# A change to a kernel

A Trainium2 kernel in raw Bass. Each change is traced through the code before it is run; then its result is given, and at the end why.

## The inputs

From the reference program:

~~~python
kernel_name = 'mk_prb_d1_jaxref_r8_654f49'
~~~

The reference program's inputs, by name, type and shape:

~~~text
L0_attn_x: float32 [2, 1024, 128]
L0_attn_Wq: float32 [128, 128]
L0_attn_Wk: float32 [128, 128]
L0_attn_Wv: float32 [128, 128]
L0_attn_Wo: float32 [128, 128]
L0_attn_lambda_q1: float32 [8]
L0_attn_lambda_k1: float32 [8]
L0_attn_lambda_q2: float32 [8]
L0_attn_lambda_k2: float32 [8]
L0_ffn_W1: float32 [128, 32]
L0_ffn_b1: float32 [32]
L0_ffn_W2: float32 [32, 8]
L0_ffn_b2: float32 [8]
L0_ffn_Wa: float32 [8, 128, 512]
L0_ffn_Wb: float32 [8, 512, 128]
~~~

## The kernel

This version passes the check below. Parts that the changes do not touch are left out, as marked.

~~~python
from contextlib import ExitStack
import math
import numpy as np
import concourse.bass as bass
from concourse import mybir
ALU = mybir.AluOpType
ACT = mybir.ActivationFunctionType
F32 = mybir.dt.float32
F32R = mybir.dt.float32r
I32 = mybir.dt.int32
AX = mybir.AxisListType
P = 128
BATCH, SEQ = 2, 1024
TOKENS = BATCH * SEQ
TILES = TOKENS // P
TB = SEQ // P
BANK = 512
CHUNKS = TOKENS // BANK
CB = SEQ // BANK
HEADS, SUBHEADS, DQ, DV = 8, 16, 8, 16
# ... lines 21 to 25 left out
QUAD = 32
GJ = P // QUAD
GB = SUBHEADS // GJ
GROUPS = BATCH * GB
PROD_ROWS = 3 * DQ
MAX_ROW = PROD_ROWS
ZONES, TOP_K, FF, ROUTER = 8, 3, 512, 32
FC = FF // P
PICKS = TOP_K * BATCH
UZ = CB * FC
UNITS = PICKS * UZ
H_LEAD = 3
H_BUFS = 4
# ... lines 39 to 46 left out
KQ_OWN, KQ_BUFS = 3, 5
LEAD_BANKS = 3
LEAD = UNITS * LEAD_BANKS // GJ
SLOTS = 2 * ALL_UNITS + 2 * GROUPS
MAX_STEPS = 116
# ... lines 52 to 58 stand in the diff
def half_slot(hx):
    return min(33 * hx + 44, SLOTS - 1)
def lead_slots(n):
    return [divmod(x, GJ) for x in range(n * LEAD_BANKS, (n + 1) * LEAD_BANKS)]
def lead_ring(t, k):
# ... lines 64 to 70 stand in the diff
        extra = (t % 8 == 2 and t > 2) + (t == QUADS - 1)
        for k in range(GJ + extra):
# ... lines 73 to 79 left out
def last_lead_slot(banks, steps=UNITS):
    t, k = lead_slots(steps - 1)[-1]
    return max(x for x in range(quad_slot(t) + k + 1) if SLOT_BANK[x] in banks)
# ... lines 83 to 86 left out
HEADS_AT = (MAX_STEPS + 4, MAX_STEPS + 5, ALL_STEPS - 3)
PLACE = (0, 2, 1, 3)
# ... lines 89 to 101 stand in the diff
        ps = ctx.enter_context(nc.psum_tensor("ps", [P, 8, BANK], F32))
        base = (nc.sbuf_base + 31) // 32 * 32
        ctx.enter_context(nc.sbuf_tensor("arena", [P, ARENA // 4], F32))
        def region(start, *parts):
            at, made = start, []
            for name, shape, dt in parts:
                made.append(nc.alloc_sbuf_tensor_at(name, shape, dt, offset=base + at))
# ... lines 109 to 115 stand in the diff
            ("V", [P, GROUPS * TB * 2 * QUAD], F32),
            ("xnH", [P, TOKENS], F32R), ("xnL", [P, TOKENS], F32R),
            ("Q", [P, KQ_OWN, SEQ], F32R), ("K", [P, KQ_OWN, SEQ], F32R),
            ("lam_in", [DQ, 4], F32), ("w1_in", [P, ROUTER], F32), ("b1_in", [ROUTER, 1], F32),
            ("w2_in", [ROUTER, ZONES], F32), ("b2_in", [1, ZONES], F32), ("eps", [P, 1], F32),
            ("stats", [P, TILES, 6], F32), ("mv", [P, TILES, 2], F32), ("rstd", [P, TILES], F32), ("shift", [P, TILES], F32),
# ... lines 122 to 128 stand in the diff
            ("tab", [P, 4, SEQ], F32),
            ("rope", [P, 2, BANK], F32))
# ... lines 131 to 138 stand in the diff
            ("wb_f", [P, 2, FF], F32), ("wbH", [P, 2, FF], F32R), ("wbL", [P, 2, FF], F32R),
            ("h", [P, HF_BUFS, BANK], F32), ("hH", [P, H_BUFS, BANK], F32R), ("hL", [P, H_BUFS, BANK], F32R),
# ... lines 141 to 145 left out
        assert r3b <= r3 and max(r4, r4b) <= ARENA, (ARENA, r1, r2, r3, r4, r4b)
        V = V1[:].rearrange("p (g t h d) -> p g t h d", g=GROUPS, t=TB, h=2)
# ... lines 148 to 153 stand in the diff
        k_scr = nc.dram_tensor("k_scr", (GROUPS, P, SEQ), F32, kind="Internal").ap()
        q_scr = nc.dram_tensor("q_scr", (GROUPS, P, SEQ), F32, kind="Internal").ap()
# ... lines 156 to 162 stand in the diff
            sem("scr_out"), sem("fill_out"), sem("qmax_in"), sem("out_done"))
        kq_in = [sem(f"kq_in{i}") for i in range(KQ_BUFS)]
        sp_waited, pool_waited = sem("sp_waited"), sem("pool_waited")
        fills, fills2 = sem("fills"), sem("fills2")
        zeros_done, warm, mv_done, sd_done, shift_done, xn_done, xa_done = sem("zeros_done"), sem("warm"), sem("mv_done"), sem("sd_done"), sem("shift_done"), sem("xn_done"), sem("xa_done")
        xt_done, xh_done, xl_done, id_done = sem("xt_done"), sem("xh_done"), sem("xl_done"), sem("id_done")
        wh_done, w_split = sem("wh_done"), sem("w_split")
        proj_done, rot_done, rope_done, ropeh_done, ropel_done = (
            sem("proj_done"), sem("rot_done"), sem("rope_done"), sem("ropeh_done"), sem("ropel_done"))
        v_done, v_out = sem("v_done"), sem("v_out")
        vt_ps, vt_done = sem("vt_ps"), sem("vt_done")
        pool_ps, pool_done, hid_ps, hid_sb, logit_ps, negl, expl, wsel, wb_ps, wbc_done = (
# ... lines 175 to 180 stand in the diff
        wbh_done, wb_split, h_done, hl_done = sem("wbh_done"), sem("wb_split"), sem("h_done"), sem("hl_done")
        g1_done, gelu_done, hs_free, z_out = sem("g1_done"), sem("gelu_done"), sem("hs_free"), sem("z_out")
        slot_made = [sem(f"made{j}") for j in range(GJ)]
        half_made, slot_read, neg_f_done, neg_high, neg_done = (
            sem("half_made"), sem("slot_read"), sem("neg_f_done"), sem("neg_high"), sem("neg_done"))
# ... lines 186 to 189 left out
        heads_ps, sq_done, ss_done, std_done, rcp_done, rms_done, an_done, ant_done, o_ps, o_done = (
            sem("heads_ps"), sem("sq_done"), sem("ss_done"), sem("std_done"), sem("rcp_done"), sem("rms_done"),
            sem("an_done"), sem("ant_done"), sem("o_ps"), sem("o_done"))
        block = ctx.enter_context(nc.Block())
        @block.sync
        def _(sp):
# ... lines 196 to 202 stand in the diff
                for half in range(2):
                    sp.dma_start(scr[half * GB:(half + 1) * GB].rearrange("g (j s r) t -> (g j) s r t", j=GJ, r=DQ)[:, 3],
                                 source).then_inc(fill_out, 16)
            sp.wait_ge(fills2, 1)
            fill_rows(k_scr, V1[:, 0:SEQ])
            sp.wait_ge(zeros_done, 1)
# ... lines 209 to 220 stand in the diff
            def raw_load(e, zone):
                sp.sem_inc(sp_waited, 1)
                sp.dma_start(wa_raw[:, e % 2, :], wa[zone]).then_inc(raw_in[e % 2], 16)
                sp.dma_start(wb_raw[:, e % 2, :], wb[zone]).then_inc(raw_in[e % 2], 16)
            def raw_next(e):
                sp.wait_ge(wa_split, e + 1)
                sp.sem_inc(sp_waited, 1)
                sp.wait_ge(wb_done, e + 1)
                raw_load(e + 2, zones[e + 2])
            def kq_load(i):
                sp.sem_inc(sp_waited, 1)
                sp.dma_start(Ks[i % KQ_BUFS].bitcast(F32), k_scr[i]).then_inc(kq_in[i % KQ_BUFS], 16)
                sp.dma_start(Qs[i % KQ_BUFS].bitcast(F32), q_scr[i]).then_inc(kq_in[i % KQ_BUFS], 16)
            def max_rows(hx):
                i, half = hx // 2, hx % 2
                sp.wait_ge(slot_read, half_slot(hx) + 1)
                for part, row in ((max_hl[0:16], MAX_ROW), (max_hl[16:32], MAX_ROW + 1)):
                    dst = Qs[i % KQ_BUFS][row:P:QUAD, half * BANK:(half + 1) * BANK].bitcast(F32)
# ... lines 239 to 266 stand in the diff
            sp.wait_ge(g1_done, UNITS)
            sp.sem_inc(sp_waited, 1)
            for i in range(KQ_OWN, KQ_BUFS):
# ... lines 270 to 285 left out
        def _(pool):
            nc.gpsimd.memset(eps[:], EPS).then_inc(fills, 1)
            nc.gpsimd.memset(V1[:], 1.0).then_inc(fills2, 1)
            pool.wait_ge(wh_done, 1)
# ... lines 290 to 300 stand in the diff
            def rope_add(m):
                pool.wait_ge(rot_done, 2 * (m + 1))
                if m >= 2:
# ... lines 304 to 323 stand in the diff
            def wb_zone_low(e):
                par = e % 2
                pool.wait_ge(wbh_done, e + 1)
                nc.gpsimd.tensor_tensor(wbL[:, par, :], wb_f[:, par, :], wbH[:, par, :], ALU.subtract).then_inc(wb_split, 1)
# ... lines 328 to 336 left out
            def h_low(n):
                pool.wait_ge(gelu_done, n + 1)
                pool.sem_inc(pool_waited, 1)
                pool.wait_ge(hs_free, n + 1)
# ... lines 341 to 363 stand in the diff
                if n % UZ == 5 and e < PICKS:
                    wb_zone_low(e)
# ... lines 366 to 391 left out
                    shares_of_rows(s // TB - 1)
        @block.scalar
# ... lines 394 to 399 stand in the diff
            nc.scalar.activation(lt[:, 7:8], eps[:], ACT.Sqrt).then_inc(warm, 1)
            act.wait_ge(w_arr, 16)
            nc.scalar.activation(wH[:], w_in[:], ACT.Copy).then_inc(wh_done, 1)
            def root(b):
                act.wait_ge(mv_done, TB * (b + 1))
                nc.scalar.activation(rstd[:, b * TB:(b + 1) * TB], mv[:, b * TB:(b + 1) * TB, 1], ACT.Sqrt,
                                     bias=eps[:, 0:1]).then_inc(sd_done, 1)
            def normal(b):
                act.wait_ge(shift_done, b + 1)
                for n in range(b * TB + FC, (b + 1) * TB):
                    nc.scalar.activation(XN[:, n, :], X[:, n, :], ACT.Identity, scale=rstd[:, n:n + 1],
                                         bias=shift[:, n:n + 1]).then_inc(xa_done, 1)
            def xn_high(c):
# ... lines 413 to 471 stand in the diff
                    act.wait_ge(hl_done, n + 1 - HF_BUFS)
                nc.scalar.activation(h[:, n % HF_BUFS, :], ps[:, 6 + n % 2, :], ACT.Gelu_apprx_tanh).then_inc(h_done, 1)
                act.wait_ge(hs_free, n + 1)
                nc.scalar.activation(hH[:, n % H_BUFS, :], ps[:, 6 + n % 2, :], ACT.Gelu_apprx_tanh).then_inc(gelu_done, 1)
            def wb_zone_high(e):
                act.wait_ge(wb_done, e + 1)
                nc.scalar.activation(wbH[:, e % 2, :], wb_f[:, e % 2, :], ACT.Copy).then_inc(wbh_done, 1)
            def sums_copy(c):
                act.wait_ge(hs_free, H_BUFS + sum_steps(c))
                nc.scalar.activation(zT[:, c * BANK:(c + 1) * BANK], ps[:, c, :], ACT.Copy).then_inc(z_out, 1)
# ... lines 482 to 492 stand in the diff
            def exps(n, par):
                for jj in range(2):
# ... lines 495 to 504 left out
            def roots(c, end):
                act.wait_ge(ss_done, end)
                nc.scalar.activation(sd[:, c:end, :], ss[:, c:end, :], ACT.Sqrt, scale=1.0 / DV,
                                     bias=epsc[:, 0:1]).then_inc(std_done, 1)
# ... lines 509 to 528 left out
        def _(dve):
# ... lines 530 to 535 left out
            def statistics(b):
                dve.wait_ge(x_in[b], 16)
                for n in range(b * TB, (b + 1) * TB):
                    last = nc.vector.bn_stats(stats[:, n, :], X[:, n, :])
# ... lines 540 to 543 left out
            def normal(b):
                r, v, t = rstd[:, b * TB:(b + 1) * TB], lnt[:, 0, :], lnt[:, 1, :]
                dve.wait_ge(sd_done, b + 1)
                link(nc.vector.reciprocal(r, r))
                link(nc.vector.tensor_scalar(v, mv[:, b * TB:(b + 1) * TB, 1], EPS, -0.5, ALU.add, ALU.mult))
                link(nc.vector.tensor_tensor(t, r, r, ALU.mult))
                link(nc.vector.tensor_tensor(t, t, v, ALU.mult))
                link(nc.vector.scalar_tensor_tensor(r, t, 1.5, r, ALU.add, ALU.mult))
                nc.vector.scalar_tensor_tensor(shift[:, b * TB:(b + 1) * TB], mv[:, b * TB:(b + 1) * TB, 0], -1.0, r,
                                               ALU.mult, ALU.mult).then_inc(shift_done, 1)
                for n in range(b * TB, b * TB + FC):
                    nc.vector.tensor_scalar(XN[:, n, :], X[:, n, :], mv[:, n, 0:1], rstd[:, n:n + 1],
                                            ALU.subtract, ALU.mult).then_inc(xn_done, 1)
            def xn_low(c):
# ... lines 558 to 569 stand in the diff
                    nc.vector.tensor_tensor(rot[:, m % ROT_BUFS, r, :], ps[:, proj_bank(k), :],
                                            tab[:, 2 * kind + r, c * BANK:(c + 1) * BANK],
                                            ALU.mult).then_inc(rot_done, 1)
            statistics(0)
            moments(0)
            normal(0)
            statistics(1)
# ... lines 577 to 590 stand in the diff
                if e >= 2:
                    dve.wait_ge(hs_free, H_BUFS + UZ * (e - 1))
                w = wbc[:, e:e + 1]
                nc.vector.tensor_scalar(wb_f[:, par, :], wb_raw[:, par, :], w, None, ALU.mult).then_inc(wb_done, 1)
# ... lines 595 to 601 stand in the diff
            eq = rt[:, 128:192].rearrange("b (e j) -> b e j", j=ZONES)
            tri = cst[0:BATCH, C_TRI:C_TRI + 64].rearrange("b (e j) -> b e j", j=ZONES)
# ... lines 604 to 613 left out
            at = rt[:, 64:64 + TOP_K * ZONES].rearrange("b (r e) -> b r e", e=ZONES)
# ... lines 615 to 622 left out
            nc.vector.tensor_scalar(pick[:], rt[:, 35:35 + TOP_K], ZONES - 1.0, None, ALU.min).then_inc(pick_done, 1)
            link(nc.vector.tensor_tensor(both[:, 0], at, rt[:, 16:24].unsqueeze(1).broadcast_to([BATCH, TOP_K, ZONES]),
                                         ALU.mult))
            link(nc.vector.tensor_reduce(rt[:, 32:32 + TOP_K], both[:, 0], AX.X, ALU.add))
            link(nc.vector.tensor_reduce(rt[:, 3:4], rt[:, 32:32 + TOP_K], AX.X, ALU.add))
# ... lines 628 to 641 stand in the diff
                nc.vector.tensor_reduce(part_max[:, tile // FC % 2, j * FC + tile % FC, sh:sh + 1],
                                        ps[:, SLOT_BANK[quad_slot(t) + k], :], AX.X, ALU.max).then_inc(slot_read, 1)
# ... lines 644 to 659 left out
            def lambdas():
# ... lines 661 to 674 left out
                nc.vector.scalar_tensor_tensor(comb[:], cst[:, C_E1:C_E1 + 2 * QUAD], nlc, comb[:],
                                               ALU.mult, ALU.add).then_inc(comb_done, 1)
# ... lines 677 to 682 stand in the diff
                if part == 0:
                    dve.wait_ge(a_out, a + 1)
# ... lines 685 to 738 left out
        def _(pe):
            mm = nc.tensor.matmul
            def keep_warm(n):
                for _ in range(n):
                    mm(ps[:, 7, :], Q[:, 1, 0:P], Q[:, 1, 0:BANK], start=True, stop=True)
# ... lines 744 to 746 left out
            def turn(c):
                pe.wait_ge(xa_done if c % CB else xn_done, FC * (c // CB + 1))
                for k in range(FC):
                    last = nc.tensor.transpose(ps[:, c, k * P:(k + 1) * P], XN[:, c * FC + k, :], ident)
                last.then_inc(xt_done, 1)
            def pool_sums(b):
                for n in range(b * TB, (b + 1) * TB):
                    last = mm(ps[:, 7, 96 + b:97 + b], XN[:, n, :], cst[:, C_ONE:C_ONE + 1], start=n == b * TB,
                              stop=n == (b + 1) * TB - 1)
                last.then_inc(pool_ps, 1)
            def three(o, lh, ll, rh, rl, start, stop):
                mm(o, lh, rh, start=start, stop=False)
                mm(o, lh, rl, start=False, stop=False)
                return mm(o, ll, rh, start=False, stop=stop)
# ... lines 761 to 832 stand in the diff
                c, f, par = chunk(n), n % FC, n // UZ % 2
                t = slice(c * BANK, (c + 1) * BANK)
# ... lines 835 to 837 left out
            def second(n):
                f = n % FC
                end = n // UZ % TOP_K == TOP_K - 1 and f == FC - 1
                par, f = n // UZ % 2, slice(f * P, (f + 1) * P)
                mm(ps[:, chunk(n), :], wbH[:, par, f], hH[:, n % H_BUFS, :], start=False, stop=False, skip_group_check=True)
# ... lines 843 to 856 stand in the diff
                if SLOT_BEFORE[x] is not None:
                    pe.wait_ge(slot_read, SLOT_BEFORE[x] + 1)
                elif SLOT_BANK[x] < CB:
                    pe.wait_ge(z_out, SLOT_BANK[x] + 1)
            def half_transpose(hx):
# ... lines 862 to 865 left out
                ring_free(x)
                nc.tensor.transpose(ps[0:32, SLOT_BANK[x], 0:P], neg_max[:, hx % 2, :].bitcast(F32), ident).then_inc(half_made, 1)
# ... lines 868 to 875 stand in the diff
                if k == GJ - 1 and t % TB == 2 and t > 2:
                    half_transpose(t // TB - 1)
            def heads_sum(c):
# ... lines 879 to 882 left out
                for g in range(GB):
# ... lines 884 to 886 left out
                    last = mm(o[:, :, g // 2, :], comb[:], U[:, a * HALF_U:(a + 1) * HALF_U], start=True, stop=True)
# ... lines 888 to 893 left out
            def probs_v(s, par):
                st = s % TB
                for k in range(GJ):
                    j = PLACE[k]
                    last = mm(ps[QUAD * j:QUAD * (j + 1), B_PV, :], Vg[:, par, st, j // 2, :], E[:, s % 2, k, :],
# ... lines 899 to 907 stand in the diff
                    if a % UZ == 0:
                        pe.wait_ge(wa_split, a // UZ + 1)
# ... lines 910 to 918 stand in the diff
                second(n)
            pe.wait_ge(qmax_in, 32)
            pe.wait_ge(slot_read, last_lead_slot((0, 1)) + 1)
            pe.sem_inc(e_free, 2)
# ... lines 923 to 964 left out
            def product(c, count):
                pe.wait_ge(ant_done, count)
                for k in range(FC):
                    last = mm(ps[:, O_BANK[c], k * P:(k + 1) * P], AnT[:, (c * FC + k) * P:(c * FC + k + 1) * P],
# ... lines 969 to 982 left out
def shape_constants():
    c = np.zeros((P, C_END), np.float32)
    r = np.arange(P)
    c[:, C_ID:C_ID + P] = np.eye(P)
    for j in range(GJ):
        for i in range(QUAD):
            c[QUAD * j + i, (C_E0 if j % 2 == 0 else C_E1) + (j // 2) * QUAD + i] = 1
    for b in range(BATCH):
        c[b, C_SEL + b * P:C_SEL + (b + 1) * P] = 1
# ... lines 992 to 998 stand in the diff
    sv = (np.arange(0, DQ, 2, dtype=np.float32) + np.float32(0.4 * DQ)) / np.float32(1.4 * DQ)
    scale = sv[None, :].astype(np.float64) ** ((pos - SEQ // 2) / 512.0)[:, None]
    scale = np.concatenate([scale, scale], axis=-1)
    sign = np.where(np.arange(DQ) % 2 == 0, -1.0, 1.0)[None, :]
# ... lines 1003 to 1014 stand in the diff
        "x": g["L0_attn_x"].reshape(TOKENS, P),
# ... lines 1016 to 1021 left out
        "b2": g["L0_ffn_b2"].reshape(1, ZONES),
# ... lines 1023 to 1028 stand in the diff
    nc = bacc.Bacc("TRN2", target_bir_lowering=False, num_devices=1)
    args = [nc.dram_tensor(k, v.shape, mybir.dt.from_np(v.dtype), kind="ExternalInput").ap() for k, v in arrays.items()]
# ... lines 1031 to 1034 left out
~~~

## The check

Each version is built for the chip and then run in the instruction-level simulator with its race detector on. The run must end, and the outputs must be finite and agree with the reference within bounds. A version can fail by a data race, a semaphore race, a deadlock, NaN or inf, wrong values, a read of memory that it has not written, or a refusal by the build. The simulator fills memory that was never written with NaN and refuses most reads of bytes that still belong to an earlier tile.

## Change 1, to the kernel above

~~~diff
--- before.py
+++ after.py
@@ -52,7 +52,7 @@
 NB = BANK // QUAD
 HALF_U = NB * DV
 ARENA = 206 * 1024
-C_ID, C_E0, C_E1, C_SEL, C_TRI, C_PLACE, C_ZONE, C_ONE, C_END = 0, 128, 192, 256, 512, 576, 600, 624, 752
+C_ID, C_E0, C_E1, C_SEL, C_TRI, C_PLACE, C_ZONE, C_ONE, C_K1, C_END = 0, 128, 192, 256, 512, 576, 600, 624, 752, 753
 RING, B_PV = (4, 5, 7), 6
 def quad_slot(t):
     return 4 * t + max(0, (t - 3) // 8)
@@ -64,7 +64,7 @@
     if t >= LEAD:
         return RING
     n = (GJ * t + k) // LEAD_BANKS
-    return (4, 5, 2, 3) if n < 22 else (4, 5, 3, 0) if n < 26 else (4, 5, 0, 1)
+    return (4, 5, 2) if n < 22 else (4, 5, 0) if n < 26 else (4, 5, 0, 1)
 def ring_tables():
     banks, before, last = [], [], {}
     for t in range(QUADS):
@@ -89,13 +89,20 @@
 TAIL_ORDER = (0, 1, 3, 2)
 HEADS_BANK = RING + (0,)
 O_BANK = (1, 2, 3, B_PV)
+PROJ = ((0, 0), (1, 0), (1, 1), (0, 1), (0, 2), (0, 3), (1, 2), (1, 3))
+PROJ_BANK = ((4, 5), (6, 0), (1, 4), (5, 6))
+STRIP_BANK = (0, 0, 1, 1)
+X_BANK = 3
+V_BANK = (2, 3, X_BANK, X_BANK)
+BESIDE = {0: ("value", 2), 1: ("turn", 2), 2: ("value", 3), 3: ("turn", 3)}
+BESIDE.update({5 + 2 * k: ("project", 8 + k) for k in range(8)})
 def proj_bank(k):
-    return 4 + (k % 3 if k < 14 else k % 2)
+    return PROJ_BANK[k // 2][k % 2] if k < 8 else X_BANK
 def sum_steps(c):
     return UZ * TOP_K * (c // CB + 1) - FC * (CB - 1 - c % CB)
 def strip(j):
     return slice(QUAD * j, QUAD * (j + 1))
-def build(nc, x, wqkv, wo, lam, w1, b1, w2, b2, wa, wb, consts, tables, out):
+def build(nc, x, wqkv, wo, lam, w1, b1, w2, b2, wa, wb, consts, strips, tables, out):
     with ExitStack() as ctx:
         def sem(name):
             return ctx.enter_context(nc.semaphore(name))
@@ -109,7 +116,7 @@
                 at += (4 * math.prod(shape[1:]) + 31) // 32 * 32
             return made, at
         (X, cst, wo_in, identR, XN, V1, xnH, xnL, Q, K, lam_in, w1_in, b1_in, w2_in, b2_in, eps, stats, mv, rstd, shift,
-         ss, sd, pooled, hid, rt, wbc, pick, lam_p, lam_e, lt, epsc, limit, lnt, comb, part_max, neg_f, neg_max, max_hl), r1 = region(
+         ss, sd, pooled, hid, rt, wbc, pick, lam_p, lam_e, lt, epsc, limit, lnt, comb, sel, part_max, neg_f, neg_max, max_hl), r1 = region(
             0,
             ("X", [P, TILES, P], F32), ("cst", [P, C_END], F32), ("wo_in", [P, P], F32),
             ("identR", [P, P], F32R), ("XN", [P, TILES, P], F32),
@@ -122,7 +129,7 @@
             ("ss", [P, CHUNKS, QUAD], F32), ("sd", [P, CHUNKS, QUAD], F32), ("pooled", [P, BATCH], F32), ("hid", [ROUTER, BATCH], F32), ("rt", [BATCH, 256], F32),
             ("wbc", [P, PICKS], F32), ("pick", [BATCH, TOP_K], I32), ("lam_p", [DQ, 2], F32), ("lam_e", [P, 2], F32),
             ("lt", [P, 8], F32), ("epsc", [P, 1], F32), ("limit", [P, 1], F32), ("lnt", [P, 2, TB], F32), ("comb", [P, 2 * QUAD], F32),
-            ("part_max", [P, 2, 16, 2], F32), ("neg_f", [P, 2, 16], F32),
+            ("sel", [QUAD, 4, P], F32R), ("part_max", [P, 2, 16, 2], F32), ("neg_f", [P, 2, 16], F32),
             ("neg_max", [P, 2, 2 * 16], F32R), ("max_hl", [2 * 16, 2, P], F32R))
         (tab, rope), r2 = region(
             r1,
@@ -131,8 +138,7 @@
         (ropeH, ropeL, w_in, wH, wL), r3 = region(
             r2, ("ropeH", [P, 2, SEQ], F32R), ("ropeL", [P, 2, SEQ], F32R),
             ("w_in", [P, 5, P], F32), ("wH", [P, 5, P], F32R), ("wL", [P, 5, P], F32R))
-        (zT, Vg), r3b = region(
-            r2, ("zT", [P, TOKENS], F32), ("Vg", [P, 2, TB, 2, QUAD], F32))
+        (Vg,), r3b = region(r2, ("Vg", [P, 2, TB, 2, QUAD], F32))
         (wa_raw, wb_raw, waH, waL, wb_f, wbH, wbL, h, hH, hL, rot, vT), r4 = region(
             r3, ("wa_raw", [P, 2, FF], F32), ("wb_raw", [P, 2, FF], F32),
             ("waH", [P, 2, FF], F32R), ("waL", [P, 2, FF], F32R),
@@ -148,6 +154,7 @@
         ident = cst[:, C_ID:C_ID + P]
         ones = cst[:, C_ONE:C_ONE + P]
         RES = XN
+        zT = XN[:].rearrange("p n d -> p (n d)")
         Qs = [Q[:, i, :] for i in range(KQ_OWN)] + [xnH[:, 0:SEQ], xnL[:, 0:SEQ]]
         Ks = [K[:, i, :] for i in range(KQ_OWN)] + [xnH[:, SEQ:], xnL[:, SEQ:]]
         sq = [V1[:, k * BANK:(k + 1) * BANK] for k in range(2)]
@@ -156,7 +163,7 @@
         def products(th):
             return AT[:, th, :].rearrange("p (k c) -> p k c", c=QUAD)[:, :, 0:DV]
         x_in = [sem(f"x_in{b}") for b in range(BATCH)]
-        c_in, w_arr, s_in = sem("c_in"), sem("w_arr"), sem("s_in")
+        c_in, w_arr, s_in, sel_in = sem("c_in"), sem("w_arr"), sem("s_in"), sem("sel_in")
         tab_in = [sem("tab_q"), sem("tab_k")]
         raw_in = [sem(f"raw_in{i}") for i in range(2)]
         scr_out, fill_out, qmax_in, out_done = (
@@ -175,6 +182,8 @@
             sem("pool_ps"), sem("pool_done"), sem("hid_ps"), sem("hid_sb"), sem("logit_ps"),
             sem("negl"), sem("expl"), sem("wsel"), sem("wb_ps"), sem("wbc_done"))
         pick_done = sem("pick_done")
+        strip_ps, strip_out = sem("strip_ps"), sem("strip_out")
+        sel_done = sem("sel_done")
         lam_prod, lam_ps, lam_exp, comb_done = sem("lam_prod"), sem("lam_ps"), sem("lam_exp"), sem("comb_done")
         dch = sem("dch")
         wah_done, wa_split, wb_done = sem("wah_done"), sem("wa_split"), sem("wb_done")
@@ -196,7 +205,6 @@
             for b in range(BATCH):
                 sp.dma_start(X[:, b * TB:(b + 1) * TB, :],
                              x[b * SEQ:(b + 1) * SEQ, :].rearrange("(n p) d -> p n d", p=P)).then_inc(x_in[b], 16)
-            sp.wait_ge(x_in[1], 16)
             for kind in range(2):
                 sp.dma_start(tab[:, 2 * kind:2 * kind + 2, :], tables[:, 2 * kind:2 * kind + 2, :]).then_inc(tab_in[kind], 16)
             def fill_rows(scr, source):
@@ -209,12 +217,13 @@
             fill_rows(q_scr, Q[:, 1, :].bitcast(F32))
             def scratch(n):
                 b, kind = n // 2, n % 2
-                sp.wait_ge(ropel_done, CB * (n + 1))
+                sp.wait_ge(ropel_done, (4, 3, 6, 8)[n])
+                g0 = 1 if b == 0 else 0
                 for part, places in ((ropeH, ((0, 1), (0, 2))[kind]), (ropeL, ((2,), (1,))[kind])):
                     for s in places:
-                        dst = (q_scr, k_scr)[kind][b * GB:(b + 1) * GB].rearrange(
+                        dst = (q_scr, k_scr)[kind][b * GB + g0:(b + 1) * GB].rearrange(
                             "g (j s r) t -> (g j) s r t", j=GJ, r=DQ)[:, s]
-                        sp.dma_start(dst, part[:, n % 2, :].bitcast(F32)).then_inc(scr_out, 16)
+                        sp.dma_start(dst, part[g0 * GJ * DQ:, n % 2, :].bitcast(F32)).then_inc(scr_out, 16)
             def picked(e):
                 b, place = e // TOP_K, e % TOP_K
                 return sp.value_load(pick[b:b + 1, place:place + 1], min_val=0, max_val=ZONES - 1)
@@ -239,28 +248,28 @@
                     sp.dma_start(dst.rearrange("j (t c) -> j t c", c=P), part[:, half, :].bitcast(F32)).then_inc(qmax_in, 16)
                 sp.wait_ge(qmax_in, 32 * (hx + 1))
                 sp.sem_inc(sp_waited, 1)
+            sp.wait_ge(pick_done, 2)
+            zones = [picked(0)]
+            raw_load(0, zones[0])
+            zones += [picked(1)]
+            raw_load(1, zones[1])
+            scratch(1)
+            sp.wait_ge(scr_out, 48)
             scratch(0)
-            sp.wait_ge(scr_out, 48)
-            scratch(1)
-            sp.wait_ge(pick_done, 2)
-            zones = [picked(0), picked(1)]
-            raw_load(0, zones[0])
-            raw_load(1, zones[1])
+            zones += [picked(e) for e in range(2, PICKS)]
             sp.wait_ge(fill_out, 64)
             sp.sem_inc(sp_waited, 1)
             sp.wait_ge(scr_out, 48 * 2)
-            kq_load(0)
-            zones += [picked(e) for e in range(2, PICKS)]
             for i in range(1, KQ_OWN):
                 kq_load(i)
             raw_next(0)
+            raw_next(1)
             scratch(2)
             sp.wait_ge(scr_out, 48 * 3)
-            raw_next(1)
+            raw_next(2)
+            max_rows(0)
             scratch(3)
             sp.wait_ge(scr_out, 48 * 4)
-            raw_next(2)
-            max_rows(0)
             raw_next(3)
             for hx in range(1, 4):
                 max_rows(hx)
@@ -290,11 +299,12 @@
             nc.gpsimd.tensor_tensor(wL[:], w_in[:], wH[:], ALU.subtract).then_inc(w_split, 1)
             def wa_zone(e):
                 par = e % 2
-                pool.wait_ge(raw_in[par], 32 * (e // 2 + 1))
-                if e >= 2:
-                    pool.wait_ge(g1_done, UZ * (e - 1))
-                    pool.sem_inc(pool_waited, 1)
-                nc.gpsimd.tensor_copy(waH[:, par, :], wa_raw[:, par, :]).then_inc(wah_done, 1)
+                if e:
+                    pool.wait_ge(raw_in[par], 32 * (e // 2 + 1))
+                    if e >= 2:
+                        pool.wait_ge(g1_done, UZ * (e - 1))
+                        pool.sem_inc(pool_waited, 1)
+                    nc.gpsimd.tensor_copy(waH[:, par, :], wa_raw[:, par, :]).then_inc(wah_done, 1)
                 pool.wait_ge(wah_done, e + 1)
                 nc.gpsimd.tensor_tensor(waL[:, par, :], wa_raw[:, par, :], waH[:, par, :],
                                         ALU.subtract).then_inc(wa_split, 1)
@@ -304,20 +314,13 @@
                     pool.wait_ge(ropel_done, m - 1)
                 nc.gpsimd.tensor_tensor(rope[:, m % 2, :], rot[:, m % ROT_BUFS, 0, :], rot[:, m % ROT_BUFS, 1, :],
                                         ALU.add).then_inc(rope_done, 1)
-            def rope_high(m):
-                n, c = m // CB, m % CB
-                pool.wait_ge(rope_done, m + 1)
-                if c == 0:
+            def rope_low(m):
+                kind, c = PROJ[m]
+                n, c = 2 * (c // CB) + kind, c % CB
+                pool.wait_ge(ropeh_done, m + 1)
+                if m >= 4 and c == 0:
                     pool.sem_inc(pool_waited, 1)
-                    pool.wait_ge(scr_out, 48 * (n - 1))
-                nc.gpsimd.tensor_copy(ropeH[:, n % 2, c * BANK:(c + 1) * BANK],
-                                      rope[:, m % 2, :]).then_inc(ropeh_done, 1)
-            def rope_low(m):
-                n, c = m // CB, m % CB
-                pool.wait_ge(ropeh_done, m + 1)
-                if n >= 2 and c == 0:
-                    pool.sem_inc(pool_waited, 1)
-                    pool.wait_ge(scr_out, 48 * (n - 1))
+                    pool.wait_ge(scr_out, 48 * 2)
                 nc.gpsimd.tensor_tensor(ropeL[:, n % 2, c * BANK:(c + 1) * BANK], rope[:, m % 2, :],
                                         ropeH[:, n % 2, c * BANK:(c + 1) * BANK],
                                         ALU.subtract).then_inc(ropel_done, 1)
@@ -341,23 +344,23 @@
                 nc.gpsimd.tensor_tensor(hL[:, n % H_BUFS, :], h[:, n % HF_BUFS, :], hH[:, n % H_BUFS, :],
                                         ALU.subtract).then_inc(hl_done, 1)
             rope_add(0)
-            for m in range(1, 4):
-                rope_add(m)
-                rope_low(m - 1)
+            rope_add(1)
+            rope_low(0)
+            rope_low(1)
+            rope_add(2)
+            rope_add(3)
+            rope_low(2)
+            wa_zone(0)
             rope_low(3)
-            rope_add(4)
-            rope_low(4)
-            wa_zone(0)
-            rope_add(5)
-            rope_low(5)
-            wa_zone(1)
             wb_zone_low(0)
             for n in range(UNITS):
                 h_low(n)
-                if n in (3, 7):
-                    rope_add(6 + n // FC)
-                    rope_high(6 + n // FC)
-                    rope_low(6 + n // FC)
+                if n == 1:
+                    wa_zone(1)
+                if n in (9, 13, 17, 21):
+                    rope_add(4 + (n - 9) // 4)
+                if n in (11, 15, 19, 23):
+                    rope_low(4 + (n - 11) // 4)
                 e = n // UZ + 1
                 if e >= 2 and n % UZ == 2 and e < PICKS:
                     wa_zone(e)
@@ -394,6 +397,7 @@
         def _(act):
             act.dma_start(cst[:], consts).then_inc(c_in, 16)
             act.dma_start(w_in[:], wqkv).then_inc(w_arr, 16)
+            act.dma_start(h[0:QUAD, 0, :], strips).then_inc(sel_in, 16)
             for dst, src in ((w1_in, w1), (b1_in, b1), (w2_in, w2), (b2_in, b2), (lam_in, lam), (wo_in, wo)):
                 act.dma_start(dst[:], src).then_inc(s_in, 16)
             act.wait_ge(fills, 1)
@@ -413,59 +417,71 @@
                 act.wait_ge(xt_done, c + 1)
                 nc.scalar.activation(xnH[:, c * BANK:(c + 1) * BANK], ps[:, c, :], ACT.Copy).then_inc(xh_done, 1)
             def rope_high(m):
-                n, c = m // CB, m % CB
+                kind, c = PROJ[m]
+                n, c = 2 * (c // CB) + kind, c % CB
                 act.wait_ge(rope_done, m + 1)
-                if n >= 2 and c == 0:
-                    act.wait_ge(scr_out, 48 * (n - 1))
+                if m >= 4 and c == 0:
+                    act.wait_ge(scr_out, 48 * 2)
                 nc.scalar.activation(ropeH[:, n % 2, c * BANK:(c + 1) * BANK], rope[:, m % 2, :],
                                      ACT.Copy).then_inc(ropeh_done, 1)
+            def strip_evacuate(m):
+                kind, c = PROJ[m]
+                act.wait_ge(strip_ps, m + 1)
+                dst, src = (Qs, Ks)[kind][0][:, c * BANK:(c + 1) * BANK], ps[:, STRIP_BANK[m], :]
+                if kind:
+                    nc.scalar.activation(dst, src, ACT.Identity, bias=cst[:, C_K1:C_K1 + 1]).then_inc(strip_out, 1)
+                else:
+                    nc.scalar.activation(dst, src, ACT.Copy).then_inc(strip_out, 1)
             def values_turn(c):
                 act.wait_ge(vt_ps, c + 1)
                 if c >= 2:
                     act.wait_ge(v_done, c - 1)
-                nc.scalar.activation(vT[:, c % 2, :], ps[:, c, :], ACT.Copy).then_inc(vt_done, 1)
+                nc.scalar.activation(vT[:, c % 2, :], ps[:, V_BANK[c], :], ACT.Copy).then_inc(vt_done, 1)
             def values_out(c):
                 act.wait_ge(v_done, c + 1)
                 for k in range(FC):
                     last = nc.scalar.activation(
                         V[:, c // CB * GB:(c // CB + 1) * GB, (c % CB) * FC + k, :, 0:DV],
-                        ps[:, c, k * P:(k + 1) * P].rearrange("p (g h d) -> p g h d", g=GB, h=2), ACT.Copy)
+                        ps[:, V_BANK[c], k * P:(k + 1) * P].rearrange("p (g h d) -> p g h d", g=GB, h=2), ACT.Copy)
                 last.then_inc(v_out, 1)
+            act.wait_ge(c_in, 16)
+            nc.scalar.activation(identR[:], ident, ACT.Copy).then_inc(id_done, 1)
+            act.wait_ge(sel_in, 16)
+            nc.scalar.activation(sel[:].rearrange("p k m -> p (k m)"), h[0:QUAD, 0, :], ACT.Copy).then_inc(sel_done, 1)
             root(0)
-            act.wait_ge(c_in, 16)
             normal(0)
             xn_high(0)
             xn_high(1)
             root(1)
+            nc.scalar.activation(lt[:, 5:6], eps[:], ACT.Tanh).then_inc(warm, 1)
             normal(1)
-            rope_high(0)
             xn_high(2)
             xn_high(3)
-            rope_high(1)
+            rope_high(0)
             act.wait_ge(pool_ps, BATCH)
             nc.scalar.activation(pooled[:], ps[:, 7, 96:96 + BATCH], ACT.Copy, scale=1.0 / SEQ).then_inc(pool_done, 1)
             act.wait_ge(hid_ps, 1)
             act.wait_ge(s_in, 16 * 6)
             nc.scalar.activation(hid[:], ps[0:ROUTER, 7, 8:8 + BATCH], ACT.Tanh, bias=b1_in[:, 0:1]).then_inc(hid_sb, 1)
-            rope_high(2)
             act.wait_ge(lam_ps, 1)
             nc.scalar.activation(lam_e[:], ps[:, 7, 32:34], ACT.Exp).then_inc(lam_exp, 1)
             act.wait_ge(negl, 1)
             nc.scalar.activation(rt[:, 8:16], ps[0:BATCH, 7, 16:16 + ZONES], ACT.Exp, bias=rt[:, 0:1]).then_inc(expl, 1)
-            rope_high(3)
+            rope_high(1)
             values_turn(0)
             values_turn(1)
+            strip_evacuate(0)
+            nc.scalar.activation(lt[:, 4:5], eps[:], ACT.Gelu_apprx_tanh).then_inc(warm, 1)
             act.wait_ge(fills2, 1)
             act.wait_ge(fill_out, 64)
             values_out(0)
             values_out(1)
-            nc.scalar.activation(identR[:], ident, ACT.Copy).then_inc(id_done, 1)
-            rope_high(4)
-            values_turn(2)
-            values_turn(3)
-            values_out(2)
-            values_out(3)
-            rope_high(5)
+            rope_high(2)
+            strip_evacuate(1)
+            rope_high(3)
+            act.wait_ge(raw_in[0], 32)
+            nc.scalar.activation(waH[:, 0, :], wa_raw[:, 0, :], ACT.Copy).then_inc(wah_done, 1)
+            strip_evacuate(2)
             def gelu(n):
                 act.wait_ge(g1_done, n + 1)
                 if n >= HF_BUFS:
@@ -482,11 +498,18 @@
             wb_zone_high(0)
             for n in range(UNITS):
                 gelu(n)
+                if n == 0:
+                    strip_evacuate(3)
+                if n in (0, 2):
+                    values_turn(2 + n // 2)
+                if n in (1, 3):
+                    values_out(2 + n // 2)
+                if n in (10, 14, 18, 22):
+                    rope_high(4 + (n - 10) // 4)
                 if n % UZ == 5 and n // UZ + 1 < PICKS:
                     wb_zone_high(n // UZ + 1)
                 for c in range(CHUNKS - 1):
                     if n == sum_steps(c) + 2:
-                        act.wait_ge(scr_out, 48 * 2 * BATCH)
                         sums_copy(c)
             nc.scalar.activation(lt[:, 6:7], eps[:], ACT.Exp).then_inc(warm, 1)
             sums_copy(CHUNKS - 1)
@@ -558,12 +581,13 @@
                 dve.wait_ge(xh_done, c + 1)
                 nc.vector.tensor_tensor(xnL[:, c * BANK:(c + 1) * BANK], ps[:, c, :],
                                         xnH[:, c * BANK:(c + 1) * BANK], ALU.subtract).then_inc(xl_done, 1)
-            def rotary(m):
-                kind, c = (m // CB) % 2, m % CB
-                for r in range(2):
+            def rotary(m, parts=(0, 1)):
+                kind, c = PROJ[m]
+                c = c % CB
+                for r in parts:
                     k = 2 * m + r
                     dve.wait_ge(proj_done, k + 1)
-                    if m % CB == 0 and r == 0 and m < 2 * CB:
+                    if m < 2 and r == 0:
                         dve.wait_ge(tab_in[kind], 16)
                     if m >= ROT_BUFS:
                         dve.wait_ge(rope_done, m - ROT_BUFS + 1)
@@ -577,14 +601,13 @@
             xn_low(0)
             moments(1)
             xn_low(1)
+            normal(1)
             rotary(0)
-            normal(1)
+            xn_low(2)
             rotary(1)
-            xn_low(2)
             xn_low(3)
             dve.wait_ge(s_in, 16 * 6)
             nc.vector.tensor_tensor(lam_p[:], lam_in[:, 0:4:2], lam_in[:, 1:4:2], ALU.mult).then_inc(lam_prod, 1)
-            rotary(2)
             def wb_zone(e):
                 par = e % 2
                 dve.wait_ge(raw_in[par], 32 * (e // 2 + 1))
@@ -595,7 +618,6 @@
             dve.wait_ge(logit_ps, 1)
             nc.vector.tensor_reduce(rt[:, 0:1], ps[0:BATCH, 7, 16:16 + ZONES], AX.X, ALU.max,
                                     negate=True).then_inc(negl, 1)
-            rotary(3)
             dve.wait_ge(expl, 1)
             e_, p_ = rt[:, 8:16], rt[:, 16:24]
             gt = rt[:, 64:128].rearrange("b (e j) -> b e j", j=ZONES)
@@ -628,14 +650,12 @@
             link(nc.vector.reciprocal(rt[:, 4:5], rt[:, 3:4]))
             nc.vector.tensor_scalar(rt[:, 48:48 + TOP_K], rt[:, 32:32 + TOP_K], rt[:, 4:5], None,
                                     ALU.mult).then_inc(wsel, 1)
-            rotary(4)
+            rotary(2)
             dve.wait_ge(wb_ps, 1)
             nc.vector.tensor_copy(wbc[:], ps[:, 7, 64:64 + PICKS]).then_inc(wbc_done, 1)
             dve.wait_ge(wbc_done, 1)
-            rotary(5)
+            rotary(3)
             wb_zone(0)
-            for m in range(6, 8):
-                rotary(m)
             def reduce_slot(t, k):
                 tile, sh, j = t // 2, t % 2, PLACE[k]
                 dve.wait_ge(slot_made[j], t + 1)
@@ -677,6 +697,9 @@
             for n in range(UNITS):
                 for t, k in lead_slots(n):
                     reduce_slot(t, k)
+                kind, at = BESIDE.get(n, (None, 0))
+                if kind == "project":
+                    rotary(at // 2, (at % 2,))
                 if n % UZ == 2 and n // UZ + 1 < PICKS:
                     wb_zone(n // UZ + 1)
             def query_rows(a, th, part):
@@ -761,72 +784,85 @@
             pe.wait_ge(w_split, 1)
             def project(k):
                 m, r = k // 2, k % 2
-                kind, c = (m // CB) % 2, (m // (2 * CB)) * CB + m % CB
+                kind, c = PROJ[m]
                 pe.wait_ge(xl_done, c + 1)
-                if k >= 3:
-                    pe.wait_ge(rot_done, k - 2 + (k >= 14))
+                if 5 <= k < 8:
+                    pe.wait_ge(rot_done, k - 4)
+                elif k == 8:
+                    pe.wait_ge(v_out, CHUNKS)
+                elif k > 8:
+                    pe.wait_ge(rot_done, k)
                 t = slice(c * BANK, (c + 1) * BANK)
                 three(ps[:, proj_bank(k), :], wH[:, 2 * kind + r, :], wL[:, 2 * kind + r, :], xnH[:, t], xnL[:, t],
                       True, True).then_inc(proj_done, 1)
+            def strip_rows(m):
+                kind, c = PROJ[m]
+                pe.wait_ge(ropel_done, m + 1)
+                if m in (0, 2):
+                    pe.wait_ge(rot_done, 4 + m // 2)
+                else:
+                    pe.wait_ge(strip_out, m)
+                if m == 0:
+                    pe.wait_ge(sel_done, 1)
+                t = slice(c * BANK, (c + 1) * BANK)
+                mm(ps[:, STRIP_BANK[m], :], sel[:, 2 * kind, :], ropeH[0:QUAD, kind, t], start=True, stop=False)
+                mm(ps[:, STRIP_BANK[m], :], sel[:, 2 * kind + 1, :], ropeL[0:QUAD, kind, t], start=False,
+                   stop=True).then_inc(strip_ps, 1)
             def values(c):
-                pe.wait_ge(xl_done, c + 1)
+                pe.wait_ge(xl_done, max(c, V_BANK[c]) + 1)
+                if c >= 2:
+                    pe.wait_ge(v_out, c)
                 t = slice(c * BANK, (c + 1) * BANK)
-                three(ps[:, c, :], wH[:, 4, :], wL[:, 4, :], xnH[:, t], xnL[:, t], True, True).then_inc(vt_ps, 1)
+                three(ps[:, V_BANK[c], :], wH[:, 4, :], wL[:, 4, :], xnH[:, t], xnL[:, t], True, True).then_inc(vt_ps, 1)
             def values_turn(c):
                 pe.wait_ge(vt_done, c + 1)
                 for k in range(FC):
-                    last = nc.tensor.transpose(ps[:, c, k * P:(k + 1) * P], vT[:, c % 2, k * P:(k + 1) * P], ident)
+                    last = nc.tensor.transpose(ps[:, V_BANK[c], k * P:(k + 1) * P], vT[:, c % 2, k * P:(k + 1) * P], ident)
                 last.then_inc(v_done, 1)
             turn(0)
             turn(1)
-            keep_warm(4)
             pool_sums(0)
             pe.wait_ge(w_split, 1)
-            for k in range(4):
-                project(k)
+            project(0)
+            project(1)
+            project(2)
             turn(2)
+            project(3)
             turn(3)
             pool_sums(1)
             project(4)
-            project(5)
             pe.wait_ge(pool_done, 1)
             pe.wait_ge(s_in, 16 * 6)
             mm(ps[0:ROUTER, 7, 8:8 + BATCH], w1_in[:], pooled[:], start=True, stop=True).then_inc(hid_ps, 1)
-            project(6)
             pe.wait_ge(lam_prod, 1)
+            mm(ps[:, 7, 32:34], cst[0:DQ, C_ONE:C_ONE + P], lam_p[:], start=True, stop=True).then_inc(lam_ps, 1)
+            project(5)
             pe.wait_ge(hid_sb, 1)
-            mm(ps[:, 7, 32:34], cst[0:DQ, C_ONE:C_ONE + P], lam_p[:], start=True, stop=True).then_inc(lam_ps, 1)
             pe.wait_ge(lam_exp, 1)
             mm(ps[0:BATCH, 7, 16:16 + ZONES], hid[:], w2_in[:], start=True, stop=False)
             mm(ps[0:BATCH, 7, 16:16 + ZONES], cst[0:1, C_ONE:C_ONE + BATCH], b2_in[:], start=False,
                stop=True).then_inc(logit_ps, 1)
-            project(7)
             values(0)
             values(1)
-            project(8)
-            project(9)
+            strip_rows(0)
+            project(6)
+            project(7)
             values_turn(0)
             values_turn(1)
-            project(10)
-            values(2)
-            values(3)
             pe.wait_ge(wsel, 1)
             for b in range(BATCH):
                 last = mm(ps[:, 7, 64 + b * TOP_K:64 + (b + 1) * TOP_K], cst[0:BATCH, C_SEL + b * P:C_SEL + (b + 1) * P],
                           rt[:, 48:48 + TOP_K], start=True, stop=True)
             last.then_inc(wb_ps, 1)
-            project(11)
-            project(12)
-            values_turn(2)
-            values_turn(3)
-            pe.wait_ge(v_out, CB)
+            strip_rows(1)
+            strip_rows(2)
             pe.wait_ge(id_done, 1)
             def start_sum(c):
                 t = slice(c * BANK, (c + 1) * BANK)
                 mm(ps[:, c, :], identR[:], xnH[:, t], start=True, stop=False, skip_group_check=True)
                 return mm(ps[:, c, :], identR[:], xnL[:, t], start=False, stop=False, skip_group_check=True)
-            start_sum(0)
-            start_sum(1).then_inc(hs_free, H_BUFS)
+            pe.wait_ge(strip_out, 2)
+            start_sum(0).then_inc(hs_free, H_BUFS)
             def chunk(n):
                 return CB * (n // (UZ * TOP_K)) + n % UZ // FC
             def first(n):
@@ -843,14 +879,12 @@
                 mm(ps[:, chunk(n), :], wbL[:, par, f], hH[:, n % H_BUFS, :], start=False, stop=False, skip_group_check=True)
                 mm(ps[:, chunk(n), :], wbH[:, par, f], hL[:, n % H_BUFS, :], start=False, stop=end,
                    skip_group_check=True).then_inc(hs_free, 1)
-            for k in range(13, 16):
-                project(k)
-            pe.wait_ge(rot_done, 12)
-            pe.wait_ge(v_out, CHUNKS)
+            pe.wait_ge(rot_done, 8)
             pe.wait_ge(wa_split, 1)
             first(0)
             pe.wait_ge(wbc_done, 1)
             first(1)
+            strip_rows(3)
             pe.wait_ge(gelu_done, 1)
             first(2)
             def ring_free(x):
@@ -868,8 +902,11 @@
             def max_slot(t, k):
                 tile, sh, j = t // 2, t % 2, PLACE[k]
                 g, x = tile // TB, quad_slot(t) + k
-                if tile % TB == 0 and sh == 0 and k == 0:
-                    pe.wait_ge(kq_in[g % KQ_BUFS], 32 * (g // KQ_BUFS + 1))
+                if g == 0:
+                    if k == 0 and t in (0, 1, TB):
+                        pe.wait_ge(strip_out, (2, 3, 4)[(0, 1, TB).index(t)])
+                elif tile % TB == 0 and sh == 0 and k == 0:
+                    pe.wait_ge(kq_in[g % KQ_BUFS], 32 * (g // KQ_BUFS + (1 if g % KQ_BUFS else 0)))
                 ring_free(x)
                 mm(ps[:, SLOT_BANK[x], :], Qs[g % KQ_BUFS][strip(j), tile % TB * P:(tile % TB + 1) * P],
                    Ks[g % KQ_BUFS][strip(j), sh * BANK:(sh + 1) * BANK], start=True, stop=True).then_inc(slot_made[j], 1)
@@ -899,9 +936,15 @@
                               start=(st == 0), stop=(st == TB - 1), skip_group_check=True)
                 last.then_inc(e_free, 1)
             for n in range(UNITS):
+                if n == 1:
+                    pe.wait_ge(strip_out, 4)
+                    start_sum(1)
                 for c in range(CB, CHUNKS):
                     if n == UZ * TOP_K + (c - CB) * FC:
-                        pe.wait_ge(slot_read, last_lead_slot((c,)) + 1)
+                        if c == X_BANK:
+                            pe.wait_ge(rot_done, 16)
+                        else:
+                            pe.wait_ge(slot_read, last_lead_slot((c,)) + 1)
                         start_sum(c)
                 a = n + H_LEAD
                 if a < UNITS:
@@ -910,9 +953,16 @@
                     pe.wait_ge(gelu_done, n + H_LEAD - 1)
                     first(a)
                 if n == 0:
-                    pe.wait_ge(rot_done, 4 * BATCH * CB)
+                    pe.wait_ge(v_out, CB)
                 for t, k in lead_slots(n):
                     max_slot(t, k)
+                kind, at = BESIDE.get(n, (None, 0))
+                if kind == "value":
+                    values(at)
+                elif kind == "turn":
+                    values_turn(at)
+                elif kind == "project":
+                    project(at)
                 if n % UZ == 0:
                     pe.wait_ge(wb_split, n // UZ + 1)
                 pe.wait_ge(hl_done, n + 1)
@@ -992,7 +1042,14 @@
     c[0:BATCH, C_PLACE:C_ZONE] = np.repeat(np.arange(TOP_K), ZONES)
     c[0:BATCH, C_ZONE:C_ONE] = np.tile(np.arange(ZONES), TOP_K)
     c[0:BATCH, C_TRI:C_TRI + 64] = (np.arange(ZONES)[None, :] < np.arange(ZONES)[:, None]).reshape(-1)
-    c[:, C_ONE:] = 1
+    c[:, C_ONE:C_K1] = 1
+    c[:, C_K1] = r % QUAD >= PROD_ROWS
+    strips = np.zeros((QUAD, 4, P), np.float32)
+    for j in range(GJ):
+        for i in range(DQ):
+            for kind, places in ((0, (0, 1)), (1, (2,)), (2, (0, 2)), (3, (1,))):
+                for at in places:
+                    strips[DQ * j + i, kind, QUAD * j + DQ * at + i] = 1
     inv_freq = np.float32(1) / np.float32(10000) ** (np.arange(0, DQ, 2, dtype=np.float32) / np.float32(DQ))
     pos = np.arange(SEQ, dtype=np.float32)
     freqs = np.repeat(pos[:, None] * inv_freq[None, :], 2, axis=-1).astype(np.float64)
@@ -1003,12 +1060,12 @@
     q = scale * DQ ** -0.5
     t = np.stack([np.cos(freqs) * q, np.sin(freqs) * sign * q, np.cos(freqs) / scale, np.sin(freqs) * sign / scale])
     t = np.tile(t.transpose(2, 0, 1), (SUBHEADS, 1, 1)).astype(np.float32)
-    return c, np.ascontiguousarray(t)
+    return c, strips, np.ascontiguousarray(t)
 def kernel(**inputs):
     import concourse.bacc as bacc
     from concourse.bass_utils import run_bass_kernel_spmd
     g = {k: np.asarray(v) for k, v in inputs.items()}
-    consts, tables = shape_constants()
+    consts, strips, tables = shape_constants()
     swap = np.arange(P) ^ 1
     wq, wk, wv = g["L0_attn_Wq"], g["L0_attn_Wk"], g["L0_attn_Wv"]
     arrays = {
@@ -1023,6 +1080,7 @@
         "wa": g["L0_ffn_Wa"],
         "wb": g["L0_ffn_Wb"].reshape(ZONES, FC, P, P).transpose(0, 2, 1, 3).reshape(ZONES, P, FF),
         "consts": consts,
+        "strips": strips.reshape(QUAD, 4 * P),
         "tables": tables,
     }
     arrays = {f"in_{k}": np.ascontiguousarray(v) for k, v in arrays.items()}
~~~

### Trace

1. Hunks, in order.
- Constants: new `C_K1` column, `C_END` 753. `lead_ring` becomes (4,5,2), then (4,5,0), then (4,5,0,1).
- `PROJ`, `PROJ_BANK`, `STRIP_BANK`, `V_BANK` and `BESIDE` are new. `X_BANK` = 3 takes values 1, 2, 3 and projections 8 to 15.
- SBUF: `sel` [32,4,128] F32R is added, `zT` becomes a view of `XN`, and `Vg` moves to the start of `r2`.
- Semaphores: `sel_in`, `sel_done`, `strip_ps`, `strip_out`.
- SP: `scratch` skips group 0, its order and thresholds change, and `kq_load(0)` goes.
- Pool: `waH` of zone 0 and `rope_high` move to ACT; the rope order changes and late ropes go to units 9 to 23.
- ACT: loads and copies `sel`, adds `strip_evacuate`, and moves values 2 and 3 and ropes 4 to 7 into the gelu loop.
- DVE: rotary order changes, and single rotary parts run beside units.
- PE: new bank waits, `strip_rows`, the lam product moves before `hid_sb`, `start_sum(1)` goes to n = 1, and `BESIDE` work follows `max_slot`.
- Host: `strips` and the `C_K1` column.

2. Space. `sel` adds 4·128·4 = 2048 bytes per partition. `cst` goes from 3008 to 3012 bytes, padded to 3040, so 32 more. `r4` rises by 2080. The shapes of `rot` and `vT` and the constants `HF_BUFS` and `ROT_BUFS` are in lines left out, so no total can be formed.

3. Early projection banks. k = 0..7 use 4, 5, 6, 0, 1, 4, 5, 6. `project(3)` writes bank 0, which `turn(0)` filled; `pe.wait_ge(xl_done, c + 1)` with c = 0 means `xn_low(0)` has read it, and that copy itself waited for `xh_done`. `project(4)` writes bank 1 with c = 1, so `xl_done` ≥ 2. k = 5, 6, 7 wait `rot_done` ≥ 1, 2, 3, the readers of k = 0, 1, 2. All close.

4. Strips. `strip_rows(0)` reuses bank 0 after `rot_done` ≥ 4 (k = 3 read). `strip_rows(1)` waits `strip_out` ≥ 1. `strip_rows(2)` uses bank 1 after `rot_done` ≥ 5 (k = 4 read). `strip_rows(3)` waits `strip_out` ≥ 3. `sel` is written by ACT before `sel_done`, awaited at m = 0. Operands start at partition 0 with 32 rows, F32R on both sides. The K bias `C_K1` is 1 on rows 24 to 31 of each strip. These close.

5. Scratch thresholds. `PROJ` finishes kind 0 of batch 0 at m = 3 and kind 1 at m = 2, so (4, 3) are right. Batch 1 finishes at m = 5 and m = 7, so (6, 8) are right. Skipping group 0 leaves partitions 32 to 127 against three groups of four j and eight r, 96 rows on both sides.

6. Does the prologue reach the unit loop?
- SP issues `raw_load(0)` after `pick_done`, before `scratch(1)`. ACT copies `waH` after `rope_high(3)`; Pool's `wa_zone(0)` waits `wah_done` ≥ 1 after `rope_add(3)`, which is what `rope_high(3)` needs. There is no cycle.
- PE issues `strip_rows(1)` and `strip_rows(2)` after the wb products. DVE's `rotary(3)` needs only `project(7)`, issued earlier. ACT evacuates strip 2 before `wb_zone_high(0)`.
- PE then runs `first(0)`, `first(1)`, `strip_rows(3)`, and waits `gelu_done` ≥ 1.

7. Does moving the lam product expose bank 7? PE now issues the hid product with `.then_inc(hid_ps, 1)`, waits `lam_prod`, and writes `ps[:, 7, 32:34]`. ACT, released by `hid_ps`, reads `ps[0:ROUTER, 7, 8:8 + BATCH]` for Tanh. The wait `pe.wait_ge(hid_sb, 1)` now comes after the lam product, and `lam_prod` is DVE's and unrelated to that read. The Trainium skill (PSUM) says a TensorE write and a ScalarE read of one bank and quadrant collide even at disjoint columns. A possible fault: the bytes are disjoint, and the overlap depends on when `lam_prod` arrives.

8. PE, unit n = 0. `a = n + H_LEAD` = 3, below `UNITS` = 48. 3 % 8 is not 0, so `wa_split` is skipped. Then `pe.wait_ge(gelu_done, n + H_LEAD - 1)` asks for `gelu_done` ≥ 2. Only then come `first(3)`, the `v_out` wait, the `max_slot` calls and `BESIDE[0]` = ("value", 2), that is `values(2)`, which raises `vt_ps` from 2 to 3.

9. ACT, unit n = 0. `gelu(0)` raises `gelu_done` to 1. `strip_evacuate(3)` waits `strip_ps` ≥ 4, met by PE's `strip_rows(3)` issued before the loop. Next, `if n in (0, 2): values_turn(2 + n // 2)` calls `values_turn(2)`, whose first line is `act.wait_ge(vt_ps, c + 1)` = 3. The second gelu comes only in the next trip.

10. Can anything break this circle?
- `vt_ps` is incremented only in PE's `values`. `values(0)` and `values(1)` ran in the prologue, giving 2, and the third is behind PE's `gelu_done` ≥ 2.
- `gelu_done` is incremented once per `gelu(n)` by the hH activation; the h activation increments `h_done`. Its second increment is behind ACT's `vt_ps` ≥ 3.
- Could one engine pass its wait? The Trainium skill (PSUM) gives ScalarE as strict FIFO, and (TensorE) allows PE only to pull LDWEIGHTS ahead while matmuls stay in program order. `values(2)` cannot overtake the waiting `first(3)`.
PE waits for ACT and ACT for PE, on every schedule.

11. The same pattern at later trips, had the first passed: at n = 1 PE wants `gelu_done` ≥ 3 before `values_turn(2)`, while ACT holds at 2 in `values_out(2)` waiting `v_done` ≥ 3. At n = 2 PE wants 4 while ACT has 3 in `values_turn(3)`. PE leads by `H_LEAD`, and the ACT partners sit one trip too early for it.

12. Remaining places.
- Late projections: k = 8 runs at n = 5 after `v_out` ≥ 4, k = 9 at n = 7. Pool's `rope_add(4)` follows `h_low(9)` and needs `rot_done` ≥ 10; ACT's `rope_high(4)` follows gelu 10. PE's waits up to k = 9 at n = 7 do not depend on these, so they close.
- Bank 3 for chunk 3 waits `rot_done` ≥ 16; k = 15 is at n = 19, `start_sum(3)` at n = 28.
- `zT` over `XN`: the turns and pool sums read `XN` long before the first `sums_copy`; the `RES` uses are in lines left out.
- `Vg` over `ropeH`: its writer is in a part left out.

13. Weighing. The bank 7 overlap of step 7 is earlier in the program but depends on timing and on how disjoint columns are judged. The circle of steps 8 to 10 is certain: ACT at `vt_ps` ≥ 3, PE at `gelu_done` ≥ 2, in the first unit. The forecast is a hang, with the bank conflict as the main alternative.

Verdict before the run: it deadlocks (chance of passing: 4 in 100).

### Result

The version failed with a data race.

~~~text
PsumBankConflict: PSUM bank conflict (core 0): Activation READ(ps) and the earlier PE WRITE(ps) both use PSUM bank 7, partitions 0-31, and nothing orders them: the earlier instruction is PE instruction #79 and engine Activation is only synchronized with PE instructions through #78.
Prior Instruction I-3525 :  PE Matmult wait:S[lam_prod]>=1 out=[dt.float32@ps_set+3616:[[4096, 128], [1, 2]]] in=[dt.float32@lam_p_76_set:[[2, 8], [1, 2]], dt.float32@cst_50_set+624:[[753, 8], [1, 128]]] start_tensor_calc=True stop_tensor_calc=True tile_size=(32, 128) tile_position=(0, 0)  update:S[lam_ps]++1
Current Instruction I-857 : ACT Activation wait:S[s_in]>=96 out=[dt.float32@hid_72_set:[[2, 32], [1, 2]]] in=[dt.float32@ps_set+3592:[[4096, 32], [1, 2]], dt.float32@b1_in_61_set:[[1, 32], [1, 1]], 1, 0] func=ActivationFunctionType.Tanh  update:S[hid_sb]++1
~~~

## Trying a fix

Step 7 found it: PE #79 writes `ps_set+3616` (bank 7, column 32), while the Tanh, synchronized only through #78, reads `ps_set+3592` (column 8). The `hid_sb` wait must precede the lam product again. The circle of steps 8 to 10 also needs ACT's values one trip later.

~~~diff
--- before.py
+++ after.py
@@ -501,8 +501,8 @@
                 if n == 0:
                     strip_evacuate(3)
-                if n in (0, 2):
+                if n in (1, 3):
                     values_turn(2 + n // 2)
-                if n in (1, 3):
-                    values_out(2 + n // 2)
+                if n in (2, 4):
+                    values_out(1 + n // 2)
                 if n in (10, 14, 18, 22):
                     rope_high(4 + (n - 10) // 4)
@@ -836,7 +836,7 @@
             mm(ps[0:ROUTER, 7, 8:8 + BATCH], w1_in[:], pooled[:], start=True, stop=True).then_inc(hid_ps, 1)
             pe.wait_ge(lam_prod, 1)
+            pe.wait_ge(hid_sb, 1)
             mm(ps[:, 7, 32:34], cst[0:DQ, C_ONE:C_ONE + P], lam_p[:], start=True, stop=True).then_inc(lam_ps, 1)
             project(5)
-            pe.wait_ge(hid_sb, 1)
             pe.wait_ge(lam_exp, 1)
             mm(ps[0:BATCH, 7, 16:16 + ZONES], hid[:], w2_in[:], start=True, stop=False)
~~~

The Tanh finishes before PE writes bank 7 again. ACT's values work in trips 1 to 4 now meets PE's from units 0 to 3: each partner needs `gelu_done` of only 2, 3, 4 and 5, already given. `values(3)` still gets `v_out` of 3, and `project(8)` gets 4 before unit 5. The remaining risk lies in left-out lines: the writer of `Vg`, the uses of `RES` over `zT`, and the space total. Chance of passing: 77 in 100.

The patched version passed the check.

The run confirms that the two edits together pass; it was not run on a chip, and neither edit was tried alone, so the need for the second rests on the code. The patch cures the fault. It gives up issuing the lam product ahead of the Tanh's end, which the change had gained, and ACT takes up values 2 and 3 a trip later. The printed lines show no other place to mend.

## Why change 1 failed

The rule that decides the case is in the message and in the Trainium skill on PSUM: two engines may not use one bank and quadrant at once, whatever the columns. Before the change `pe.wait_ge(hid_sb, 1)` stood directly before the lam product, so the Tanh had ended.

On a chip an actual overlap raises `PSUM_COLLISION` and can corrupt the read, so harm is possible, depending on timing (not run).

The trace in hindsight. Step 7 found the exact pair and the moved `hid_sb` wait, but called it only "a possible fault" because the overlap depends on when `lam_prod` arrives, and step 13 ranked it below the hang. What went unchecked was that the detector objects to a pair that nothing orders, whether or not the accesses overlap in that run. Step 13 also left open "how disjoint columns are judged", although the page cited in step 7 had settled that. The pair sits in the prologue, before `for n in range(UNITS)`, while the circle lies in unit 0.

The circle of steps 8 to 10 holds in the printed code, but the failing run reported the bank conflict and no deadlock, and no run had the circle without the conflict. The patched version has neither: ACT calls `values_turn(2)` after `gelu(1)`, when `gelu_done` is already the 2 that PE needs to reach `values(2)`.

To carry over. When a PE product is moved ahead of a wait, check that every ACT or DVE read or write of the same PSUM bank and quadrant is still ordered against it, disjoint columns included. Rank an unordered pair in the prologue ahead of a hang in a later loop, because the race detector does not need the accesses to overlap.
